# Interleaving the first five shared-expert pairs with the drain iterations of the main token loop

A Trainium2 kernel in raw Bass, reviewed for correctness before it was run.

## The reference

~~~python
import numpy as np
import jax
import jax.numpy as jnp
def _softmax(x, axis=-1):
    return jax.nn.softmax(x, axis=axis)
def _gelu(x):
    return jax.nn.gelu(x, approximate=True)
def _silu(x):
    return jax.nn.silu(x)
def _sigmoid(x):
    return jax.nn.sigmoid(x)
def _layernorm(x, axis=-1, eps=1e-05):
    m = jnp.mean(x, axis=axis, keepdims=True)
    v = jnp.var(x, axis=axis, keepdims=True)
    return (x - m) / jnp.sqrt(v + eps)
def _scatter_add(tgt, idx, src, axis=0):
    return tgt.at[idx].add(src)
def _segment_sum(src, seg, n):
    return jax.ops.segment_sum(src, seg, n)
kernel_name = 'mk_vit_tower_d1_tok_img512_r4_a38f97'
def setup_inputs(seed: int=0):
    np.random.seed(seed)
    _w = jnp.asarray
    def _rec_inputs():
        import jax
        import jax.numpy as jnp
        _rk = jax.random.key(seed)
        x = 7.57192e-06 + 1.00007 * jax.random.normal(jax.random.fold_in(_rk, 1), (128, 64, 64, 3), jnp.float32)
        return x
    x = _rec_inputs()
    def _L0_tok_setup():
        import jax, jax.numpy as jnp
        import numpy as np
        B, H, W, C = (64, 224, 224, 3)
        P, D = (16, 128)
        LN_EPS = 0.001
        def _shift4(x):
            pad = lambda a, spec: jnp.pad(a, spec)
            right = pad(x[:, :, :-1, :], ((0, 0), (0, 0), (1, 0), (0, 0)))
            left = pad(x[:, :, 1:, :], ((0, 0), (0, 0), (0, 1), (0, 0)))
            down = pad(x[:, :-1, :, :], ((0, 0), (1, 0), (0, 0), (0, 0)))
            up = pad(x[:, 1:, :, :], ((0, 0), (0, 1), (0, 0), (0, 0)))
            return [right, left, down, up]
        key = jax.random.key(seed)
        k0, k1, k2 = jax.random.split(key, 3)
        x = jax.random.normal(k0, (B, H, W, C), jnp.float32)
        conv_w = jax.random.normal(k1, (P, P, 5 * C, D), jnp.float32) * 0.02
        conv_b = jnp.zeros((D,), jnp.float32)
        gamma = jnp.ones((D,), jnp.float32)
        beta = jnp.zeros((D,), jnp.float32)
        dense_w = jax.random.normal(k2, (D, D), jnp.float32) * 0.02
        dense_b = jnp.zeros((D,), jnp.float32)
        return {'x': x, 'conv_w': conv_w, 'conv_b': conv_b, 'gamma': gamma, 'beta': beta, 'dense_w': dense_w, 'dense_b': dense_b}
    _L0_tok_all = _L0_tok_setup()
    _L0_tok_in = {k: v for k, v in _L0_tok_all.items() if k in ('conv_w', 'conv_b', 'gamma', 'beta', 'dense_w', 'dense_b')}
    del _L0_tok_all
    def _L0_attn_setup():
        import jax, jax.numpy as jnp
        import numpy as np
        import math
        HEADS = 8
        key = jax.random.key(seed)
        ks = jax.random.split(key, 9)
        B, T, E = (2, 512, 128)
        s = 1.0 / math.sqrt(E)
        return {'x': jax.random.normal(ks[0], (B, T, E), jnp.float32), 'wq': jax.random.normal(ks[1], (E, E), jnp.float32) * s, 'bq': jax.random.normal(ks[2], (E,), jnp.float32) * s, 'wk': jax.random.normal(ks[3], (E, E), jnp.float32) * s, 'bk': jax.random.normal(ks[4], (E,), jnp.float32) * s, 'wv': jax.random.normal(ks[5], (E, E), jnp.float32) * s, 'bv': jax.random.normal(ks[6], (E,), jnp.float32) * s, 'wg': jax.random.normal(ks[7], (E, E), jnp.float32) * s, 'bg': jax.random.normal(ks[8], (E,), jnp.float32) * s}
    _L0_attn_all = _L0_attn_setup()
    _L0_attn_in = {k: v for k, v in _L0_attn_all.items() if k in ('wq', 'bq', 'wk', 'bk', 'wv', 'bv', 'wg', 'bg')}
    del _L0_attn_all
    def _L0_ffn_setup():
        import jax, jax.numpy as jnp
        import numpy as np
        E = 64
        K = 2
        D = 128
        H = 64
        NSH = 2
        ROUTE_SCALE = 2.5
        CAP = 256
        STD = 0.02
        key = jax.random.key(seed)
        ks = jax.random.split(key, 8)
        x = jax.random.normal(ks[0], (4, 512, D), dtype=jnp.float32)
        gate_w = jax.random.normal(ks[1], (E, D), dtype=jnp.float32) * STD
        w1 = jax.random.normal(ks[2], (E, D, H), dtype=jnp.float32) * STD
        w3 = jax.random.normal(ks[3], (E, D, H), dtype=jnp.float32) * STD
        w2 = jax.random.normal(ks[4], (E, H, D), dtype=jnp.float32) * STD
        sw1 = jax.random.normal(ks[5], (D, H * NSH), dtype=jnp.float32) * STD
        sw3 = jax.random.normal(ks[6], (D, H * NSH), dtype=jnp.float32) * STD
        sw2 = jax.random.normal(ks[7], (H * NSH, D), dtype=jnp.float32) * STD
        return {'x': x, 'gate_w': gate_w, 'w1': w1, 'w3': w3, 'w2': w2, 'sw1': sw1, 'sw3': sw3, 'sw2': sw2}
    _L0_ffn_all = _L0_ffn_setup()
    _L0_ffn_in = {k: v for k, v in _L0_ffn_all.items() if k in ('gate_w', 'w1', 'w3', 'w2', 'sw1', 'sw3', 'sw2')}
    del _L0_ffn_all
    return {'x': x, 'L0_tok_conv_w': _L0_tok_in['conv_w'], 'L0_tok_conv_b': _L0_tok_in['conv_b'], 'L0_tok_gamma': _L0_tok_in['gamma'], 'L0_tok_beta': _L0_tok_in['beta'], 'L0_tok_dense_w': _L0_tok_in['dense_w'], 'L0_tok_dense_b': _L0_tok_in['dense_b'], 'L0_attn_wq': _L0_attn_in['wq'], 'L0_attn_bq': _L0_attn_in['bq'], 'L0_attn_wk': _L0_attn_in['wk'], 'L0_attn_bk': _L0_attn_in['bk'], 'L0_attn_wv': _L0_attn_in['wv'], 'L0_attn_bv': _L0_attn_in['bv'], 'L0_attn_wg': _L0_attn_in['wg'], 'L0_attn_bg': _L0_attn_in['bg'], 'L0_ffn_gate_w': _L0_ffn_in['gate_w'], 'L0_ffn_w1': _L0_ffn_in['w1'], 'L0_ffn_w3': _L0_ffn_in['w3'], 'L0_ffn_w2': _L0_ffn_in['w2'], 'L0_ffn_sw1': _L0_ffn_in['sw1'], 'L0_ffn_sw3': _L0_ffn_in['sw3'], 'L0_ffn_sw2': _L0_ffn_in['sw2']}
def reference(x, L0_tok_conv_w, L0_tok_conv_b, L0_tok_gamma, L0_tok_beta, L0_tok_dense_w, L0_tok_dense_b, L0_attn_wq, L0_attn_bq, L0_attn_wk, L0_attn_bk, L0_attn_wv, L0_attn_bv, L0_attn_wg, L0_attn_bg, L0_ffn_gate_w, L0_ffn_w1, L0_ffn_w3, L0_ffn_w2, L0_ffn_sw1, L0_ffn_sw3, L0_ffn_sw2):
    import jax
    import jax.numpy as jnp
    def _L0_tok_ref(x, conv_w, conv_b, gamma, beta, dense_w, dense_b):
        import jax, jax.numpy as jnp
        import numpy as np
        B, H, W, C = (64, 224, 224, 3)
        P, D = (16, 128)
        LN_EPS = 0.001
        def _shift4(x):
            pad = lambda a, spec: jnp.pad(a, spec)
            right = pad(x[:, :, :-1, :], ((0, 0), (0, 0), (1, 0), (0, 0)))
            left = pad(x[:, :, 1:, :], ((0, 0), (0, 0), (0, 1), (0, 0)))
            down = pad(x[:, :-1, :, :], ((0, 0), (1, 0), (0, 0), (0, 0)))
            up = pad(x[:, 1:, :, :], ((0, 0), (0, 1), (0, 0), (0, 0)))
            return [right, left, down, up]
        xs = jnp.concatenate([x, *_shift4(x)], axis=-1)
        y = jax.lax.conv_general_dilated(xs, conv_w, window_strides=(P, P), padding='VALID', dimension_numbers=('NHWC', 'HWIO', 'NHWC')) + conv_b
        y = y.reshape(y.shape[0], -1, D)
        mu = jnp.mean(y, axis=-1, keepdims=True)
        var = jnp.mean(jnp.square(y - mu), axis=-1, keepdims=True)
        y = (y - mu) * jax.lax.rsqrt(var + LN_EPS) * gamma + beta
        return y @ dense_w + dense_b
    def _L0_attn_ref(x, wq, bq, wk, bk, wv, bv, wg, bg):
        import jax, jax.numpy as jnp
        import numpy as np
        import math
        HEADS = 8
        B, T, E = x.shape
        H = HEADS
        D = E // H
        gammas = 1.0 - 2.0 ** (-5.0 - jnp.arange(H, dtype=jnp.float32))
        q = (x @ wq.T + bq).reshape(B, T, H, D)
        k = (x @ wk.T + bk).reshape(B, T, H, D)
        v = (x @ wv.T + bv).reshape(B, T, H, D)
        idx = jnp.arange(T)
        rel = idx[None, :] - idx[:, None]
        decay = jnp.where(rel[None] >= 0, gammas[:, None, None] ** rel[None].astype(jnp.float32), 0.0)
        scores = jnp.einsum('bihd,bjhd->bhij', q, k) / math.sqrt(D)
        scores = scores * decay[None]
        out = jnp.einsum('bhij,bjhd->bihd', scores, v).reshape(B, T, E)
        gate = jax.nn.silu(x @ wg.T + bg)
        return gate * out
    def _L0_ffn_ref(x, gate_w, w1, w3, w2, sw1, sw3, sw2):
        import jax, jax.numpy as jnp
        import numpy as np
        E = 64
        K = 2
        D = 128
        H = 64
        NSH = 2
        ROUTE_SCALE = 2.5
        CAP = 256
        STD = 0.02
        bs, slen, d = x.shape
        xf = x.reshape(-1, d)
        logits = xf @ gate_w.T
        scores = jax.nn.sigmoid(logits.astype(jnp.float32))
        top_scores, top_idx = jax.lax.top_k(scores, K)
        top_scores = top_scores / (top_scores.sum(-1, keepdims=True) + 1e-20)
        top_scores = top_scores * ROUTE_SCALE
        flat_e = top_idx.reshape(-1)
        x_pairs = jnp.repeat(xf, K, axis=0)
        oh = jax.nn.one_hot(flat_e, E, dtype=jnp.int32)
        pos = jnp.take_along_axis(jnp.cumsum(oh, axis=0), flat_e[:, None], axis=1)[:, 0] - 1
        buf = jnp.zeros((E, CAP, d), dtype=xf.dtype).at[flat_e, pos].set(x_pairs, mode='drop')
        h = jax.nn.silu(jnp.einsum('ecd,edh->ech', buf, w1)) * jnp.einsum('ecd,edh->ech', buf, w3)
        y = jnp.einsum('ech,ehd->ecd', h, w2)
        valid = (pos < CAP)[:, None]
        y_pairs = jnp.where(valid, y[flat_e, jnp.minimum(pos, CAP - 1)], 0.0)
        routed = (y_pairs.reshape(-1, K, d) * top_scores[..., None].astype(xf.dtype)).sum(axis=1)
        shared = jax.nn.silu(xf @ sw1) * (xf @ sw3) @ sw2
        return (shared + routed).reshape(bs, slen, d)
    h = _L0_tok_ref(x, L0_tok_conv_w, L0_tok_conv_b, L0_tok_gamma, L0_tok_beta, L0_tok_dense_w, L0_tok_dense_b)
    h = h + _L0_attn_ref(_layernorm(h, axis=-1), L0_attn_wq, L0_attn_bq, L0_attn_wk, L0_attn_bk, L0_attn_wv, L0_attn_bv, L0_attn_wg, L0_attn_bg)
    h = h + _L0_ffn_ref(_layernorm(h, axis=-1), L0_ffn_gate_w, L0_ffn_w1, L0_ffn_w3, L0_ffn_w2, L0_ffn_sw1, L0_ffn_sw3, L0_ffn_sw2)
    return h
_drawn_inputs = setup_inputs
def setup_inputs(seed=0):
    import zlib
    import numpy as np
    out = dict(_drawn_inputs(seed))
    spreads = {'L0_tok_conv_b': (0.0, 0.1),
     'L0_tok_gamma': (1.0, 0.2),
     'L0_tok_beta': (0.0, 0.1),
     'L0_tok_dense_b': (0.0, 0.1)}
    factors = {'L0_ffn_gate_w': 8.0,
     'L0_ffn_w1': 8.0,
     'L0_ffn_w3': 8.0,
     'L0_ffn_w2': 8.0,
     'L0_ffn_sw1': 8.0,
     'L0_ffn_sw3': 8.0,
     'L0_ffn_sw2': 8.0}
    for name, (base, spread) in spreads.items():
        noise = np.random.default_rng([zlib.crc32(name.encode()), seed]).standard_normal(out[name].shape)
        drawn = base * np.exp(spread * noise) if base else spread * noise
        out[name] = jnp.asarray(drawn.astype(out[name].dtype))
    for name, factor in factors.items():
        out[name] = (out[name] * factor).astype(out[name].dtype)
    return out
~~~

## The kernel before

This version passed the check below.

Parts that the change does not touch are left out, as marked.

~~~python
from contextlib import ExitStack
import numpy as np
import concourse.bass as bass
from concourse import mybir
F32 = mybir.dt.float32
BF16 = mybir.dt.bfloat16
I32 = mybir.dt.int32
U32 = mybir.dt.uint32
ALU = mybir.AluOpType
ACT = mybir.ActivationFunctionType
AX = mybir.AxisListType
P = 128
IMAGES, SIDE, CH = 128, 64, 3
PATCH = 16
GRID = SIDE // PATCH
T = GRID * GRID
TOKENS = IMAGES * T
NT = TOKENS // P
TG = 4
NG = NT // TG
GN = TG * P
TS = 2
NS = NT // TS
GB = IMAGES // NG
KP = PATCH * PATCH * CH
NCH = KP // P
NL = 3
HC = NCH // NL
EDGE = PATCH * CH
HEADS = 8
HD = P // HEADS
QM = 4
BP = 32
TB = 64
NTB = P // TB
AVC = QM * TB
NE = 64
TOPK = 2
CAP = 256
HID = 64
BLK = 128
EG = 4
NEG = NE // EG
NOV = 32
NWL = 4
WEX = NE // NWL
LN_TOK, LN = 1e-3, 1e-5
ROUTE_SCALE = 2.5
SLOTS = NE * CAP + NOV * BLK
DROP = SLOTS
ROWS = SLOTS + P
# ... lines 52 to 70 left out
NC_DECAY = HEADS * TB
NC_CONST = 3 * P + 2 * NE + QM + NC_DECAY
def tower(nc, xp, xe, wp, we, sq, w13, w2, vecs, rows, cst, out):
    ctx = ExitStack()
    with ctx:
        def sb(name, shape, dt=F32):
            return ctx.enter_context(nc.sbuf_tensor(name, shape, dt))
        def sem(name):
            return ctx.enter_context(nc.semaphore(name))
        buf = nc.dram_tensor("expert_rows", (ROWS, P), F32, kind="Internal").ap()
        C = sb("C", [P, NC_CONST])
# ... lines 82 to 88 left out
        V = sb("V", [P, 5])
        conv_b, gamma, beta, bq, bk = (V[:, n:n + 1] for n in range(5))
        R = sb("R", [P, 3 * P])
        vg_bias, dense_bias = R[:, 0:2 * P], R[:, 2 * P:3 * P]
        SQ = sb("SQ", [P, 8 * P + NE])
# ... lines 94 to 96 left out
        EW = sb("EW", [P, 2, NE, P])
        late_half = EW[:, 1].rearrange("p e n -> p (e n)")
        WP = late_half[:, 0:NCH * 5 * P].rearrange("p (l s c d) -> p l s c d", l=NL, s=5, c=HC)
        W = sb("W", [P, NCH, P])
        WE = sb("WE", [2 * EDGE, 2, P])
        gdw = sb("gdw", [P, P])
        WD = sb("WD", [P, P])
# ... lines 104 to 112 left out
        FILLR = 16
        fill = late_half[:, NCH * 5 * P:NCH * 5 * P + FILLR * P].rearrange("p (r d) -> p r d", r=FILLR)
        XR = 8
        X = sb("X", [P, 2, NCH, GN])
        XE = sb("XE", [2 * EDGE, 2, 2, GN])
# ... lines 118 to 121 left out
        EPS, VE = sb("EPS", [P, 3]), sb("VE", [P, 3])
        stats = sb("stats", [P, 3, 6])
        MV = sb("MV", [P, 2, 3, 2])
        RS = sb("RS", [P, 2, 3])
        NM = sb("NM", [P, 2, 3])
# ... lines 127 to 130 left out
        ST = sb("ST", [P, 2, HEADS, TB])
# ... lines 132 to 137 left out
        OH = sb("OH", [P, 4, TOPK, NE], BF16)
# ... lines 139 to 146 left out
        NW = 6
        NY = 4
# ... lines 149 to 170 left out
        bank = [ctx.enter_context(nc.psum_tensor(f"bank{n}", [P, 512], F32)) for n in range(5)]
        S = ctx.enter_context(nc.psum_tensor("scores", [P, 2, 512], F32))
        bank += [S[:, 0], S[:, 1], ctx.enter_context(nc.psum_tensor("bank7", [P, 512], F32))]
        CONV, A, TR, QK, VG, S0, S1, O = bank
        XT = A, S1
        GU = bank[2:4]
        Y = bank[4:6]
        SH1, SH3 = CONV[:, 0:TS * P], CONV[:, TS * P:2 * TS * P]
        c_in, decay_in, v_in, r_in, sq_in, we_in = (sem(n) for n in (
            "c_in", "decay_in", "v_in", "r_in", "sq_in", "we_in"))
        wp_in = [sem(f"wp_in{n}") for n in range(NL)]
        x_in = [[sem(f"x_in{n}_{part}") for part in range(NL + 1)] for n in range(2)]
        filled_tile, filled = sem("filled_tile"), sem("filled")
        spare_filled, drop_filled = sem("spare_filled"), sem("drop_filled")
        ones_set = sem("ones_set")
        w_ready, wd_in_ready, wd_ps, wd_ready, cvec_ready, bqm_ready, before_ready = (sem(n) for n in (
            "w_ready", "wd_in_ready", "wd_ps", "wd_ready", "cvec_ready", "bqm_ready", "before_ready"))
        conv_ps, yT_ready = sem("conv_ps"), sem("yT_ready")
        y_ps, ystat, h_ready, hstat, rs_ready, nm_ready, bvg_ready = (sem(n) for n in (
            "y_ps", "ystat", "h_ready", "hstat", "rs_ready", "nm_ready", "bvg_ready"))
        xn_ready, turned, xT_ready = sem("xn_ready"), sem("turned"), sem("xT_ready")
        qk_ps, vg_ps, qk_ready, vg_ready, g_ready = (sem(n) for n in (
            "qk_ps", "vg_ps", "qk_ready", "vg_ready", "g_ready"))
        s_ps, st_ready, av_ps, av_read, h2stat, h2_ready = (sem(n) for n in (
            "s_ps", "st_ready", "av_ps", "av_read", "h2stat", "h2_ready"))
        xf_ready, lg_ps, th_ready, oh_ready = (sem(n) for n in (
            "xf_ready", "lg_ps", "th_ready", "oh_ready"))
        acc_ready, pos_ps, pos_read, slot_ready = (sem(n) for n in (
            "acc_ready", "pos_ps", "pos_read", "slot_ready"))
        sent = [sem(f"sent{n}") for n in range(XR)]
        dve_step, pool_step = sem("dve_step"), sem("pool_step")
        count_ps, list_ready = sem("count_ps"), sem("list_ready")
        xb_in = [sem(f"xb_in{n}") for n in range(NW + 1)]
        w13_in, w2_in = [sem(f"w13_in{n}") for n in range(NWL)], [sem(f"w2_in{n}") for n in range(NWL)]
        ow_in = sem("ow_in")
        xbT_ps, xbT_ready, gu_ps, gs_ready, hT_ready, ey_ps, ys_ready = (sem(n) for n in (
            "xbT_ps", "xbT_ready", "gu_ps", "gs_ready", "hT_ready", "ey_ps", "ys_ready"))
        put, put_over, put_late = [sem(f"put{n}") for n in range(NY)], sem("put_over"), sem("put_late")
        sh_ps, shg_ready, shT_ready, so_ps, so_ready = (sem(n) for n in (
            "sh_ps", "shg_ready", "shT_ready", "so_ps", "so_ready"))
        pr_in = [sem(f"pr_in{n}") for n in range(NS)]
        fin_ready, stored = sem("fin_ready"), sem("stored")
        block = ctx.enter_context(nc.Block())
        NB = NEG + 1
        OVER = NEG - NY
        def group(i):
            return i if i < OVER else i - 1
        def loaded(i):
            return (NW, EG) if i == OVER else (group(i) % NW, group(i) // NW + 1)
        def run_before(g):
            return g + 1 if g < OVER else g + 2
        def stores(i):
            return len(range(i % NY, min(i, OVER), NY))
        MORE = NOV // EG - 1
        LAST = NT + 5
        FIRST2, LAST2 = 1, NT + 3
        def turns(i):
            return min(max(i - FIRST2 + 1, 0), LAST2 - FIRST2 + 1)
        FILLS = NE * CAP // P // FILLR
        SPARES = NOV * BLK // P // FILLR
        PACE = 6
        assert FILLS * FILLR * P == NE * CAP and SPARES * FILLR * P == NOV * BLK
        def first_blocks(g):
            return buf[g * EG * CAP:(g + 1) * EG * CAP].rearrange("(e s) w -> s e w", e=EG)[0:BLK]
        @block.sync
        def _(sp):
            def load_group(g):
                if g >= 2:
                    sp.wait_ge(conv_ps, g - 1)
                for n in range(NL):
                    if g == 0:
                        sp.dma_start(WP[:, n], wp[n]).then_inc(wp_in[n], 16)
                    sp.dma_start(X[:, g % 2, n * HC:(n + 1) * HC], xp[g, :, n * HC:(n + 1) * HC]
                                 ).then_inc(x_in[g % 2][n], 16)
                sp.dma_start(XE[:, g % 2], xe[g]).then_inc(x_in[g % 2][NL], 16)
            load_group(0)
            sp.dma_start(WE[:, :, :], we.rearrange("(c k) d -> k c d", k=2 * EDGE)).then_inc(we_in, 16)
            sp.dma_start(V[:, :], vecs).then_inc(v_in, 16)
            sp.dma_start(SQ[:, :], sq).then_inc(sq_in, 16)
            sp.dma_start(C[:, 0:NC_CONST - NC_DECAY], cst[:, 0:NC_CONST - NC_DECAY]).then_inc(c_in, 16)
            sp.dma_start(R[:, :], rows.partition_broadcast(P)).then_inc(r_in, 16)
            load_group(1)
            sp.dma_start(decay, cst[:, NC_CONST - NC_DECAY:]).then_inc(decay_in, 16)
            sp.wait_ge(filled_tile, 1)
            sp.dma_start(buf[SLOTS:ROWS], fill[:, 0]).then_inc(drop_filled, 16)
            main = buf[0:NE * CAP].rearrange("(p r) w -> p r w", p=P)
            spare = buf[NE * CAP:SLOTS].rearrange("(p r) w -> p r w", p=P)
            for n in range(FILLS):
                if n == 3:
                    load_group(2)
                sp.dma_start(main[:, n * FILLR:(n + 1) * FILLR], fill[:, :, :]).then_inc(filled, 16)
            load_group(3)
            for n in range(SPARES):
                sp.wait_ge(y_ps, PACE + n)
                sp.dma_start(spare[:, n * FILLR:(n + 1) * FILLR], fill[:, :, :]).then_inc(spare_filled, 16)
            def load_weights():
                for n in range(NWL):
                    c = slice(n * WEX, (n + 1) * WEX)
                    sp.wait_ge(y_ps, PACE + SPARES + n)
                    sp.dma_start(EW[:, 0, c], w13[c].rearrange("e d n -> d e n")).then_inc(w13_in[n], 16)
                sp.wait_ge(w_ready, NL)
                sp.wait_ge(filled, 16 * FILLS)
# ... lines 273 to 318 left out
            ov = out.rearrange("(t p) d -> p t d", p=P)
            for p in range(NS):
                sp.wait_ge(fin_ready, p + 1)
                sp.dma_start(ov[:, p * TS:(p + 1) * TS], h[:, p * TS:(p + 1) * TS]).then_inc(stored, 16)
            sp.wait_ge(stored, 16 * NS)
        @block.tensor
        def _(pe):
# ... lines 326 to 396 left out
            def places(t):
                pe.wait_ge(oh_ready, t + 1)
                if t == 0:
                    pe.wait_ge(before_ready, 1)
                    pe.wait_ge(ones_set, 1)
                pe.wait_ge(acc_ready, t + 1)
                if t >= 1:
                    pe.wait_ge(pos_read, t)
                for k in range(TOPK):
                    nc.tensor.matmul(O[:, 0:NE], before[:, :], OH[:, t % 4, k], start=(k == 0), stop=False)
                nc.tensor.matmul(O[:, 0:NE], ones[:, :], acc[:, t % 3], start=False, stop=True).then_inc(pos_ps, 1)
            def logits(t):
                pe.wait_ge(xT_ready, turns(t + 4))
                nc.tensor.matmul(TR[:, 0:NE], x2T[:, t], gw, start=True, stop=True).then_inc(lg_ps, 1)
            def shared_up(p):
                pe.wait_ge(xT_ready, turns(TS * (p + 1) + 3))
                if p == 0:
                    pe.wait_ge(yT_ready, NG)
                else:
                    pe.wait_ge(so_ready, p)
                x = x2T[:, p * TS:(p + 1) * TS].rearrange("p t n -> p (t n)")
                nc.tensor.matmul(SH1, s1, x, start=True, stop=True)
                nc.tensor.matmul(SH3, s3, x, start=True, stop=True).then_inc(sh_ps, 1)
            def shared_down(p):
                pe.wait_ge(shT_ready, p + 1)
                for n in range(TS):
                    mm = nc.tensor.matmul(SH1[:, n * P:(n + 1) * P], shT[:, n], s2, start=True, stop=True)
                mm.then_inc(so_ps, 1)
            for j in range(NCH + 2):
                conv(0, j)
            pe.wait_ge(c_in, 16)
            pe.wait_ge(sq_in, 16)
            pe.wait_ge(wd_in_ready, 1)
            nc.tensor.matmul(QK[:, 0:P], center, gdw[:, :], start=True, stop=True)
            nc.tensor.matmul(VG[:, 0:P], betab[:, :], dw, start=True, stop=True).then_inc(wd_ps, 1)
            pe.wait_ge(wd_ready, 1)
            pe.wait_ge(cvec_ready, 1)
            def conv_step(i, n):
                g, j = (i + 1) // TG + 1, 2 * ((i + 1) % TG) + n
                if i == 0:
                    conv(g, n)
                if g < NG:
                    conv(g, j)
            embed(0)
            for i in range(LAST):
                conv_step(i, 0)
                if 0 <= i - 3 < NT:
                    attend(i - 3)
                if i + 1 < NT:
                    embed(i + 1)
                if 0 <= i - 5 < NT:
                    places(i - 5)
                if 0 <= i - 2 < NT:
                    scores(i - 2)
                if FIRST2 <= i <= LAST2:
                    turn(i)
                conv_step(i, 1)
                if 0 <= i - 4 < NT:
                    logits(i - 4)
                if 0 <= i - 1 < NT:
                    project(i - 1)
            pe.wait_ge(acc_ready, NT + 1)
            pe.wait_ge(pos_read, NT)
            nc.tensor.matmul(O[:, 0:NE], ones[:, :], acc[:, NT % 3], start=True, stop=True).then_inc(count_ps, 1)
            def turn_rows(q, u, v=0, first=False, back=2):
                if not first:
                    pe.wait_ge(xbT_ready, q - back + 1)
                for e in range(EG):
                    mm = nc.tensor.transpose(XT[u][:, e * BLK:(e + 1) * BLK], xb[:, v, e], ident)
                mm.then_inc(xbT_ps, 1)
            def gate_up(q, u, w, first=False, back=2):
                if not first:
                    pe.wait_ge(hT_ready, q - back + 1)
                pe.wait_ge(xbT_ready, q + 1)
                for e in range(EG):
                    mm = nc.tensor.matmul(GU[u][:, e * BLK:(e + 1) * BLK], w[:, e], xbT[:, u, e],
                                          start=True, stop=True)
                mm.then_inc(gu_ps, 1)
            def down(q, u, w, first=False, back=2):
                if not first:
                    pe.wait_ge(ys_ready, q - back + 1)
                pe.wait_ge(hT_ready, q + 1)
                for e in range(EG):
                    mm = nc.tensor.matmul(Y[u][:, e * P:(e + 1) * P], hT[HID:P, u, e], w[HID:P, e],
                                          start=True, stop=True)
                mm.then_inc(ey_ps, 1)
            for i in range(NB + 2):
                if i < NB:
                    v, uses = loaded(i)
                    pe.wait_ge(xb_in[v], 16 * uses)
                    turn_rows(i, i % 2, v, first=i < 2)
                if 0 <= i - 1 < NB:
                    q = i - 1
                    if q == OVER:
                        pe.wait_ge(ow_in, 32 * EG)
                        gate_up(q, q % 2, w13o)
                    else:
                        g = group(q)
                        pe.wait_ge(w13_in[g * EG // WEX], 16)
                        gate_up(q, q % 2, EW[:, 0, g * EG:(g + 1) * EG], first=q < 2)
                if 0 <= i - 2 < NB:
                    q = i - 2
                    if q == OVER:
                        down(q, q % 2, w2o)
                    else:
                        g = group(q)
                        pe.wait_ge(w2_in[g * EG // WEX], 16)
                        down(q, q % 2, EW[:, 1, g * EG:(g + 1) * EG], first=q < 2)
            for p in range(NS):
                shared_up(p)
                shared_down(p)
            more = pe.value_load(ovn[0:1, 0:1], min_val=0, max_val=NOV // EG - 1)
            for n in range(MORE):
                with pe.If(more > n):
                    pe.wait_ge(xb_in[NW], 16 * EG * (n + 2))
                    pe.wait_ge(ow_in, 32 * EG * (n + 2))
                    turn_rows(n + NB, 0, NW, back=1)
                    gate_up(n + NB, 0, w13o, back=1)
                    down(n + NB, 0, w2o, back=1)
        @block.scalar
        def _(act):
            def evac_y(g):
                act.wait_ge(conv_ps, g + 1)
                if g == 0:
                    act.wait_ge(v_in, 16)
                if g >= 2:
                    act.wait_ge(y_ps, TG * (g - 1))
                nc.scalar.activation(yT[:, g % 2].rearrange("d (b p) -> d b p", p=T),
                                     CONV[:, :].rearrange("d (p b) -> d b p", p=T),
                                     ACT.Identity, bias=conv_b).then_inc(yT_ready, 1)
            def evac_turned(i):
                act.wait_ge(turned, turns(i))
                a, f = 0 <= i - 1 < NT, 0 <= i - 4 < NT
                if a and i - 3 >= 0:
                    act.wait_ge(vg_ps, i - 2)
                if a and f:
                    first, second = i - 4, NT + (i - 1) % 2
                    out, src = xT[:, first:second + 1:second - first], TR[:, 0:2 * P].rearrange("p (k n) -> p k n", k=2)
                elif a:
                    out, src = xnT[:, (i - 1) % 2], TR[:, P:2 * P]
                else:
                    out, src = x2T[:, i - 4], TR[:, 0:P]
                nc.scalar.activation(out, src, ACT.Copy).then_inc(xT_ready, 1)
            def norm_h(t):
                act.wait_ge(nm_ready, t + 2)
                if t >= 2:
                    act.wait_ge(turned, turns(t - 1))
                b = (t + 1) % 2
                nc.scalar.activation(xn[:, t % 2], h[:, t], ACT.Identity, bias=NM[:, b, 1:2], scale=RS[:, b, 1:2]
                                     ).then_inc(xn_ready, 1)
            def norm_h2(t):
                act.wait_ge(nm_ready, t + 5)
                if t >= XR:
                    act.wait_ge(sent[t % XR], 16 * TOPK * (t // XR))
                    act.wait_ge(turned, turns(t - XR + 4))
                b = t % 2
                nc.scalar.activation(xrow[:, t % XR], h[:, t], ACT.Identity, bias=NM[:, b, 2:3], scale=RS[:, b, 2:3]
                                     ).then_inc(xf_ready, 1)
            def evac_qk(t):
                act.wait_ge(qk_ps, t + 1)
                if t == 0:
                    act.wait_ge(bqm_ready, 1)
                if t >= 2:
                    act.wait_ge(s_ps, t - 1)
                for m in range(QM):
                    nc.scalar.activation(qm[:, t % 2, m], QK[:, 0:P], ACT.Identity,
                                         bias=bqm[:, m:m + 1], scale=head[:, m:m + 1])
                nc.scalar.activation(kT[:, t % 2], QK[:, P:2 * P], ACT.Identity, bias=bk).then_inc(qk_ready, 1)
            def evac_vg(t):
                act.wait_ge(vg_ps, t + 1)
                if t >= 4:
                    act.wait_ge(av_ps, t - 3)
                    act.wait_ge(av_read, t - 3)
                nc.scalar.activation(vg[:, t % 4, 0:P], VG[:, 0:P], ACT.Copy).then_inc(vg_ready, 1)
                nc.scalar.activation(vg[:, t % 4, P:2 * P], VG[:, P:2 * P], ACT.Silu).then_inc(g_ready, 1)
            def tanhs(t):
                act.wait_ge(lg_ps, t + 1)
                if t >= 2:
                    act.wait_ge(oh_ready, t - 1)
                nc.scalar.activation(th[:, t % 2], TR[:, 0:NE], ACT.Tanh, scale=0.5).then_inc(th_ready, 1)
            def shared_gate(p):
                act.wait_ge(sh_ps, p + 1)
                if p >= 1:
                    act.wait_ge(shT_ready, p)
                nc.scalar.activation(shg[:, :], SH1, ACT.Silu).then_inc(shg_ready, 1)
            evac_y(0)
            act.wait_ge(wd_ps, 1)
            nc.scalar.activation(WD[:, :], QK[:, 0:P], ACT.Copy).then_inc(wd_ready, 1)
            for i in range(LAST):
                if 0 <= i - 4 < NT:
                    norm_h2(i - 4)
                if 0 <= i - 1 < NT:
                    norm_h(i - 1)
                if FIRST2 <= i <= LAST2:
                    evac_turned(i)
                if 0 <= i - 4 < NT:
                    tanhs(i - 4)
                if i % TG == 2 and i // TG + 1 < NG:
                    evac_y(i // TG + 1)
                if 0 <= i - 1 < NT:
                    evac_qk(i - 1)
                    evac_vg(i - 1)
            def evac_rows(q, u, v=0, first=False, back=2):
                act.wait_ge(xbT_ps, q + 1)
                if not first:
                    act.wait_ge(gu_ps, q - back + 1)
                nc.scalar.activation(xbT[:, u].rearrange("p e s -> p (e s)"), XT[u][:, :], ACT.Copy
                                     ).then_inc(xbT_ready, 1)
            def gate(q, u, v=0, first=False, back=2):
                act.wait_ge(gu_ps, q + 1)
                if not first:
                    act.wait_ge(hT_ready, q - back + 1)
                nc.scalar.activation(gs[HID:P, u], GU[u][0:HID, :], ACT.Silu).then_inc(gs_ready, 1)
            for i in range(NB + 1):
                if i < NB:
                    evac_rows(i, i % 2, first=i < 2)
                if 0 <= i - 1 < NB:
                    gate(i - 1, (i - 1) % 2, first=i - 1 < 2)
            for p in range(NS):
                shared_gate(p)
            more = act.value_load(ovn[0:1, 0:1], min_val=0, max_val=NOV // EG - 1)
            for n in range(MORE):
                with act.If(more > n):
                    evac_rows(n + NB, 0, back=1)
                    gate(n + NB, 0, back=1)
        @block.vector
        def _(dve):
            steps = [0]
            def own(ins):
                steps[0] += 1
                ins.then_inc(dve_step, 1)
                dve.wait_ge(dve_step, steps[0])
            for n in range(NL):
                dve.wait_ge(wp_in[n], 16)
                c = slice(n * HC, (n + 1) * HC)
                own(nc.vector.tensor_tensor(W[:, c], WP[:, n, 0], WP[:, n, 1], ALU.add))
                for s in range(2, 5):
                    ins = nc.vector.tensor_tensor(W[:, c], W[:, c], WP[:, n, s], ALU.add)
                    if s == 4:
                        ins.then_inc(w_ready, 1)
                    else:
                        own(ins)
            dve.wait_ge(v_in, 16)
            dve.wait_ge(sq_in, 16)
            nc.vector.tensor_scalar(gdw[:, :], dw, gamma, None, ALU.mult)
            nc.vector.tensor_copy(betab[:, :], beta.to_broadcast([P, P])).then_inc(wd_in_ready, 1)
            dve.wait_ge(c_in, 16)
            nc.vector.tensor_copy(before[:, :], before_f).then_inc(before_ready, 1)
            nc.vector.tensor_scalar(bqm[:, :], head, bq, None, ALU.mult).then_inc(bqm_ready, 1)
            dve.wait_ge(r_in, 16)
            dve.wait_ge(wd_ps, 1)
            nc.vector.tensor_tensor(cvec[:, :], VG[:, 0:P], dense_bias, ALU.add).then_inc(cvec_ready, 1)
            def step(ins):
                steps[0] += 1
                ins.then_inc(dve_step, 1)
                return steps[0]
            def y_stats(t):
                dve.wait_ge(y_ps, t + 1)
                if t == 0:
                    dve.wait_ge(ones_set, 1)
                s = step(nc.vector.bn_stats(stats[:, 0], A[:, 0:P]))
                dve.wait_ge(dve_step, s)
                nc.vector.bn_aggr(MV[:, t % 2, 0], stats[:, 0]).then_inc(ystat, 1)
            def choose(t):
                dve.wait_ge(th_ready, t + 1)
# ... lines 662 to 699 left out
                                               op0=ALU.mult, op1=ALU.max).then_inc(slot_ready, 1)
            def embedded(t):
                dve.wait_ge(rs_ready, t + 1)
                if t == 0:
                    dve.wait_ge(cvec_ready, 1)
                nc.vector.scalar_tensor_tensor(out=h[:, t], in0=A[:, P:2 * P], scalar=RS[:, t % 2, 0:1],
                                               in1=cvec[:, :], op0=ALU.mult, op1=ALU.add).then_inc(h_ready, 1)
                dve.wait_ge(h_ready, t + 1)
                s = step(nc.vector.bn_stats(stats[:, 1], h[:, t]))
                dve.wait_ge(dve_step, s)
                nc.vector.bn_aggr(MV[:, (t + 1) % 2, 1], stats[:, 1]).then_inc(hstat, 1)
            def decay_scores(t):
                dve.wait_ge(s_ps, t + 1)
                if t == 0:
                    dve.wait_ge(decay_in, 16)
                if t >= 2:
                    dve.wait_ge(av_ps, t - 1)
                nc.vector.tensor_tensor(
                    ST[:, t % 2].rearrange("p (n m) i -> p n (m i)", m=QM), S[:, :, 0:QM * TB],
                    decay.rearrange("p (n f) -> p n f", n=2), ALU.mult).then_inc(st_ready, 1)
            def shared_hidden(p):
                dve.wait_ge(shg_ready, p + 1)
                if p >= 1:
                    dve.wait_ge(so_ps, p)
                nc.vector.tensor_tensor(shT[:, :].rearrange("p t n -> p (t n)"), SH3, shg[:, :],
                                        ALU.mult).then_inc(shT_ready, 1)
            def shared_add(p):
                dve.wait_ge(so_ps, p + 1)
                hp = h[:, p * TS:(p + 1) * TS].rearrange("p t n -> p (t n)")
                nc.vector.tensor_tensor(hp, SH1, hp, ALU.add).then_inc(so_ready, 1)
            y_stats(0)
            for i in range(LAST):
                if 0 <= i - 3 < NT:
                    decay_scores(i - 3)
                if 0 <= i - 5 < NT:
                    choose(i - 5)
                if i < NT:
                    embedded(i)
                if 0 <= i - 3 < NT:
                    gated(i - 3)
                if i + 1 < NT:
                    y_stats(i + 1)
                if 0 <= i - 3 < NT:
                    attended(i - 3)
                if 0 <= i - 5 < NT:
                    place(i - 5)
            dve.wait_ge(count_ps, 1)
            own(nc.vector.scalar_tensor_tensor(out=ovw[:, :], in0=expert, scalar=-float(CAP), in1=O[:, 0:NE],
                                               op0=ALU.mult, op1=ALU.add))
            own(nc.vector.scalar_tensor_tensor(out=ovv[:, :], in0=ovw[:, :], scalar=BLK + 0.5, in1=left,
                                               op0=ALU.is_gt, op1=ALU.mult))
            for n in range(NOV // 8):
                src, dst = (ovv, ovw) if n % 2 == 0 else (ovw, ovv)
                own(nc.vector.max(ovl[:, 8 * n:8 * n + 8], src[:, :]))
                if n < NOV // 8 - 1:
                    own(nc.vector.match_replace(dst[:, :], ovl[:, 8 * n:8 * n + 8], src[:, :], 0.0))
            own(nc.vector.tensor_scalar(ovf[:, :], ovl[:, :], -1.0, float(NE), ALU.mult, ALU.add))
            nc.vector.tensor_scalar(ovm[:, :], ovl[:, :], 0.5, None, ALU.is_gt)
            own(nc.vector.tensor_scalar(ova[:, :], expert[:, 0:NOV], -1.0, -float(BLK), ALU.add, ALU.mult))
            own(nc.vector.tensor_tensor(ovm[:, :], ovm[:, :], ova[:, :], ALU.mult))
            own(nc.vector.scalar_tensor_tensor(out=ovm[:, :], in0=expert[:, 0:NOV], scalar=float(BLK),
                                               in1=ovm[:, :], op0=ALU.mult, op1=ALU.add))
            nc.vector.scalar_tensor_tensor(out=ovrow[:, :], in0=ovf[:, :], scalar=float(CAP),
                                           in1=ovm[:, :], op0=ALU.mult, op1=ALU.add)
            nc.vector.tensor_scalar(ovexp[:, :], ovf[:, :], float(NE - 1), None, ALU.min)
            own(nc.vector.tensor_scalar(ovc[:, :], ovl[:, ::EG], 0.5, None, ALU.is_gt))
            own(nc.vector.tensor_reduce(ovs[:, :], ovc[:, 1:], AX.X, ALU.add))
            nc.vector.tensor_copy(ovn[:, :], ovs[:, :]).then_inc(list_ready, 1)
            chosen = top[:, :, 0:TOPK]
            own(nc.vector.tensor_scalar(chosen, chosen, 0.5, 0.5, ALU.mult, ALU.add))
            own(nc.vector.scalar_tensor_tensor(out=ssum[:, :, :], in0=top[:, :, 0:1], scalar=1e-20,
                                               in1=top[:, :, 1:2], op0=ALU.add, op1=ALU.add))
            own(nc.vector.reciprocal(srec[:, :, :], ssum[:, :, :]))
            own(nc.vector.scalar_tensor_tensor(out=pw[:, :, :], in0=chosen, scalar=ROUTE_SCALE,
                                               in1=srec[:, :, :].broadcast_to([P, NT, TOPK]),
                                               op0=ALU.mult, op1=ALU.mult))
            own(nc.vector.scalar_tensor_tensor(out=pw[:, :, :], in0=over[:, :, :], scalar=0.5, in1=pw[:, :, :],
                                               op0=ALU.is_lt, op1=ALU.mult))
            def hidden(q, u, v=0, first=False, back=2):
                dve.wait_ge(gs_ready, q + 1)
                if not first:
                    dve.wait_ge(ey_ps, q - back + 1)
                nc.vector.tensor_tensor(hT[HID:P, u].rearrange("p e s -> p (e s)"), GU[u][HID:P, :],
                                        gs[HID:P, u], ALU.mult).then_inc(hT_ready, 1)
            def evac_out(q, u):
                dve.wait_ge(ey_ps, q + 1)
                z = q % NY if q < NB else 0
                if q >= NY:
                    dve.wait_ge(put[z], 16 * (stores(q) if q < NB else stores(NY * NB)))
                if q >= NB:
                    dve.wait_ge(put_late, 16 * (NB - 1 - OVER))
                if q >= NB or q == OVER + NY:
                    dve.wait_ge(put_over, 16 * EG * max(q - NB + 1, 1))
                nc.vector.tensor_copy(ys[:, z].rearrange("p e n -> p (e n)"), Y[u][:, :]).then_inc(ys_ready, 1)
            for i in range(NB + 2):
                if 0 <= i - 1 < NB:
                    hidden(i - 1, (i - 1) % 2, first=i - 1 < 2)
                if 0 <= i - 2 < NB:
                    evac_out(i - 2, (i - 2) % 2)
            for p in range(NS):
                shared_hidden(p)
                shared_add(p)
            more = dve.value_load(ovn[0:1, 0:1], min_val=0, max_val=NOV // EG - 1)
            for n in range(MORE):
                with dve.If(more > n):
                    hidden(n + NB, 0, back=1)
                    evac_out(n + NB, 0)
            for p in range(NS):
                dve.wait_ge(pr_in[p], 16 * TOPK * TS)
                dve.wait_ge(so_ready, p + 1)
                for k in range(TOPK):
                    for t in range(p * TS, (p + 1) * TS):
                        ins = nc.vector.scalar_tensor_tensor(out=h[:, t], in0=pr[:, t, k], scalar=pw[:, t, k:k + 1],
                                                             in1=h[:, t], op0=ALU.mult, op1=ALU.add)
                        if k < TOPK - 1:
                            last = step(ins)
                    if k < TOPK - 1:
                        dve.wait_ge(dve_step, last)
                ins.then_inc(fin_ready, 1)
        @block.gpsimd
        def _(pool):
            steps = [0]
            def own(ins):
                steps[0] += 1
                ins.then_inc(pool_step, 1)
                pool.wait_ge(pool_step, steps[0])
            pool.memset(fill[:, :, :], 0.0).then_inc(filled_tile, 1)
            pool.memset(mhalf[:, :], -0.5)
            pool.memset(MV[:, :, :, :], 1.0)
            pool.memset(EPS[:, 0:1], LN_TOK)
            pool.memset(EPS[:, 1:3], LN)
            own(pool.memset(ones[:, :], 1.0))
            pool.sem_inc(ones_set, 1)
            pool.wait_ge(c_in, 16)
            pool.tensor_scalar(acc[:, 0], expert, CAP / P, None, ALU.mult).then_inc(acc_ready, 1)
            pool.memset(bvg[:, :], 0.0)
            pool.wait_ge(r_in, 16)
            own(pool.tensor_copy(bpart[:, 0], vg_bias))
            own(pool.tensor_tensor(brest[:, 0], vg_bias, bpart[:, 0], ALU.subtract))
            own(pool.tensor_copy(bpart[:, 1], brest[:, 0]))
            own(pool.tensor_tensor(brest[:, 1], brest[:, 0], bpart[:, 1], ALU.subtract))
            own(pool.tensor_copy(bpart[:, 2], brest[:, 1]))
            for n in range(3):
                own(pool.tensor_copy(bvg[n * BP:n * BP + 1], bpart[n * BP:n * BP + 1, n]))
            pool.sem_inc(bvg_ready, 1)
            def rstd(i):
# ... lines 846 to 871 left out
            def send(t, k):
# ... lines 873 to 877 left out
                pool.indirect_dma_start(
                    buf, bass.IndirectOffsetOnAxis(ap=slots[:, k, t:t + 1], axis=0),
                    xrow[:, t % XR], None).then_inc(sent[t % XR], 16)
            for i in range(LAST):
                if i <= LAST2:
                    rstd(i)
# ... lines 884 to 907 left out
def kernel(x, L0_tok_conv_w, L0_tok_conv_b, L0_tok_gamma, L0_tok_beta, L0_tok_dense_w, L0_tok_dense_b,
# ... lines 909 to 940 left out
    for name, a in (("xp", xp), ("xe", xe), ("wp", wp), ("we", we), ("sq", sq), ("w13", w13),
# ... lines 942 to 944 left out
        args.append(nc.dram_tensor(name, a.shape, mybir.dt.from_np(a.dtype), kind="ExternalInput").ap())
    res = nc.dram_tensor("out", (TOKENS, P), F32, kind="ExternalOutput").ap()
# ... lines 947 to 950 left out
~~~

## The change

The shared-expert FFN used to run for all eight token pairs after the routed experts. This version moves the first `EARLY = LAST - NT` = 5 pairs into iterations 16 to 20 of the main loop, where the embedding and convolution stages have run out of work and the CONV bank is free. Each such iteration starts one pair (`shared_up`, `shared_gate`, `shared_hidden`) and finishes the previous one (`shared_down`, `shared_add`). The remaining three pairs stay after the routed experts, with the same semaphores and buffers.

~~~diff
--- before.py
+++ after.py
@@ -222,8 +222,9 @@
         def stores(i):
             return len(range(i % NY, min(i, OVER), NY))
         MORE = NOV // EG - 1
         LAST = NT + 5
+        EARLY = LAST - NT
         FIRST2, LAST2 = 1, NT + 3
         def turns(i):
             return min(max(i - FIRST2 + 1, 0), LAST2 - FIRST2 + 1)
         FILLS = NE * CAP // P // FILLR
@@ -439,10 +440,14 @@
                     conv(g, j)
             embed(0)
             for i in range(LAST):
                 conv_step(i, 0)
+                if i > NT:
+                    shared_down(i - 1 - NT)
                 if 0 <= i - 3 < NT:
                     attend(i - 3)
+                if i >= NT:
+                    shared_up(i - NT)
                 if i + 1 < NT:
                     embed(i + 1)
                 if 0 <= i - 5 < NT:
                     places(i - 5)
@@ -454,8 +459,9 @@
                 if 0 <= i - 4 < NT:
                     logits(i - 4)
                 if 0 <= i - 1 < NT:
                     project(i - 1)
+            shared_down(EARLY - 1)
             pe.wait_ge(acc_ready, NT + 1)
             pe.wait_ge(pos_read, NT)
             nc.tensor.matmul(O[:, 0:NE], ones[:, :], acc[:, NT % 3], start=True, stop=True).then_inc(count_ps, 1)
             def turn_rows(q, u, v=0, first=False, back=2):
@@ -501,9 +507,9 @@
                     else:
                         g = group(q)
                         pe.wait_ge(w2_in[g * EG // WEX], 16)
                         down(q, q % 2, EW[:, 1, g * EG:(g + 1) * EG], first=q < 2)
-            for p in range(NS):
+            for p in range(EARLY, NS):
                 shared_up(p)
                 shared_down(p)
             more = pe.value_load(ovn[0:1, 0:1], min_val=0, max_val=NOV // EG - 1)
             for n in range(MORE):
@@ -595,8 +601,10 @@
                     evac_y(i // TG + 1)
                 if 0 <= i - 1 < NT:
                     evac_qk(i - 1)
                     evac_vg(i - 1)
+                if i >= NT:
+                    shared_gate(i - NT)
             def evac_rows(q, u, v=0, first=False, back=2):
                 act.wait_ge(xbT_ps, q + 1)
                 if not first:
                     act.wait_ge(gu_ps, q - back + 1)
@@ -611,9 +619,9 @@
                 if i < NB:
                     evac_rows(i, i % 2, first=i < 2)
                 if 0 <= i - 1 < NB:
                     gate(i - 1, (i - 1) % 2, first=i - 1 < 2)
-            for p in range(NS):
+            for p in range(EARLY, NS):
                 shared_gate(p)
             more = act.value_load(ovn[0:1, 0:1], min_val=0, max_val=NOV // EG - 1)
             for n in range(MORE):
                 with act.If(more > n):
@@ -742,8 +750,13 @@
                 if 0 <= i - 3 < NT:
                     attended(i - 3)
                 if 0 <= i - 5 < NT:
                     place(i - 5)
+                if i > NT:
+                    shared_add(i - 1 - NT)
+                if i >= NT:
+                    shared_hidden(i - NT)
+            shared_add(EARLY - 1)
             dve.wait_ge(count_ps, 1)
             own(nc.vector.scalar_tensor_tensor(out=ovw[:, :], in0=expert, scalar=-float(CAP), in1=O[:, 0:NE],
                                                op0=ALU.mult, op1=ALU.add))
             own(nc.vector.scalar_tensor_tensor(out=ovv[:, :], in0=ovw[:, :], scalar=BLK + 0.5, in1=left,
@@ -795,9 +808,9 @@
                 if 0 <= i - 1 < NB:
                     hidden(i - 1, (i - 1) % 2, first=i - 1 < 2)
                 if 0 <= i - 2 < NB:
                     evac_out(i - 2, (i - 2) % 2)
-            for p in range(NS):
+            for p in range(EARLY, NS):
                 shared_hidden(p)
                 shared_add(p)
             more = dve.value_load(ovn[0:1, 0:1], min_val=0, max_val=NOV // EG - 1)
             for n in range(MORE):
~~~

## The check

The check is the build for the chip, then a run in the instruction-level simulator with its race detector on. The run must end, and the outputs must be finite and agree with the reference within bounds. The ways it can end:

A. it passes
B. a data race: two accesses to the same memory (SBUF, PSUM or DRAM) that nothing orders, a PSUM bank conflict among them
C. a semaphore race: a wait that different increments can meet, or an increment or clear that is not ordered with a wait and can change what the wait sees
D. deadlock or hang: instructions wait on each other for ever, whether the build finds the cycle, the simulator stops, or the run times out
E. NaN or inf turns up in an output or on the way
F. wrong values: finite, but they differ from the reference by more than the check allows
G. a read of memory that was never written or still holds another tile's data, or an access out of bounds
H. the build refuses the kernel: no space, an operand or instruction that the hardware rules do not allow, or a check of the builder such as low-precision accumulation
I. the chip stops the program with an error

## The review, before the run

Constants: NT = 16, LAST = 21, EARLY = 5, NS = 8. The new calls run at i = 16..20 with p = i - 16.

**Order of waits across PE and DVE (least trusted).** In iteration i, PE issues `shared_down(i-17)`, `attend(i-3)`, `shared_up(i-16)`, then `places(i-5)`, `scores`, `turn`, `logits` and `project`. DVE issues `decay_scores(i-3)`, `choose(i-5)`, `gated(i-3)`, `attended(i-3)`, `place(i-5)`, then `shared_add(i-17)` and `shared_hidden(i-16)`.

At i = 16, p = 0, `shared_up(0)` waits only for `yT_ready` >= 4 and `xT_ready` >= 5, both long met. PE goes on to `places(11)`, DVE completes `place(11)`, ACT runs `shared_gate(0)`, and DVE runs `shared_hidden(0)`.

At i = 17, `shared_down(0)` has its `shT_ready` >= 1 from DVE's iteration 16. `attend(14)` depends on `decay_scores(14)`, which is first in DVE's iteration. Then `shared_up(1)` executes `pe.wait_ge(so_ready, p)` with p = 1. The only first increment of `so_ready` is in `shared_add(0)`, the second-to-last call of DVE's iteration 17.

Before that call DVE must finish `place(12)`. The body of `place` is not shown, but it has to consume the position counts that `places(12)` leaves in `O[:, 0:NE]`. `places(t)` signals them with `pos_ps`, and demands `pos_read` >= t before reusing the bank. ACT has no such read, and GpSimd cannot reach PSUM (Trainium skill, PSUM page), so the reader is DVE. `choose(12)` cannot be that reader, because it supplies `oh_ready` to the same `places(12)`. So `place(12)` needs `pos_ps` >= 13.

The thirteenth `pos_ps` comes from `places(12)`, which sits behind `shared_up(1)` in PE's in-order stream. The cycle is PE `so_ready` >= 1 → DVE `shared_add(0)` → DVE `place(12)` → `pos_ps` >= 13 → PE `places(12)` → behind PE's wait. No other engine increments either semaphore. ACT then stalls in `evac_turned(17)`, since `turn(17)` is also behind PE's wait.

The old tail had no such cycle, because by then every `place` was complete. Running `shared_add` before `place` on DVE, or `shared_up` after `places` on PE, would break it.

**CONV bank.** The last convolution step is at i = 10, and `evac_y(3)` gives `yT_ready` = 4 before `shared_up(0)` writes. `shared_down` overwrites SH1 only after `shT_ready`, which follows both ACT's read of SH1 and DVE's read of SH3. The next `shared_up` waits for `so_ready`. Safe, with no bank conflict visible.

**x2T.** Pair p needs turns up to i = 2p+5. `turns(TS*(p+1)+3)` is 5, 7, 9, 11, 13, all available by iteration 16 + p. Safe.

**h.** `shared_add(p)` updates tiles 2p and 2p+1 in place. `norm_h2` for both has finished, through `xf_ready`, the transpose, `xT_ready` and `so_ps`. The final accumulation still waits for `so_ready` >= p+1. Safe.

**shg and shT.** `shared_gate(p)` waits `shT_ready` >= p, and `shared_hidden(p)` waits `so_ps` >= p. Safe, provided the hidden declarations do not alias a buffer live in the main loop.

**Counts.** Each engine runs p = 0..4 early and 5..7 late, so every semaphore still reaches 8. `shared_down(4)` and `shared_add(4)` follow the loop. The new calls do not touch the `dve_step` count.

**Weights, shapes, numerics.** `sq_in` is awaited by PE before the loop. Operands and dtypes are unchanged, and the `so_ready` wait keeps the additions into h in a fixed order.

Chances: A 4%, B 3%, C 1%, D 89%, E 0.5%, F 1%, G 0.5%, H 0.5%, I 0.5%.

Forecast: D

## The result

The version deadlocked.

~~~text
DeadlockException: Deadlock detected!
simulate(): machine quiescent with 19 timeline(s) still parked — deadlock:
  core 0 I-118: parked on SemWait { wait: SyncWait { sync_type: semaphore, id: 164, ant_name: Some("sent4"), wait_mode: sem_ge_imm, wait_value: Some(64), wait_reg: None }, receive_overhead_ns: 0 }
  core 0 I-2548: parked on DeviceAcquire { device: Engine { engine: PE, component: WAIT_STAGE }, role: OTHER, parts: DeviceParts { mask: 65535, mode: 0 } }
  core 0 I-2548: parked on SemWait { wait: SyncWait { sync_type: semaphore, id: 205, ant_name: Some("so_ready"), wait_mode: sem_ge_imm, wait_value: Some(1), wait_reg: None }, receive_overhead_ns: 29 }
  core 0 I-2549: parked on DeviceAcquire { device: Engine { engine: PE, component: WAIT_STAGE }, role: OTHER, parts: DeviceParts { mask: 65535, mode: 0 } }
  core 0 I-2552: parked on DeviceAcquire { device: Engine { engine: PE, component: WAIT_STAGE }, role: OTHER, parts: DeviceParts { mask: 65535, mode: 0 } }
  core 0 I-3537: parked on SemWait { wait: SyncWait { sync_type: semaphore, id: 139, ant_name: Some("turned"), wait_mode: sem_ge_imm, wait_value: Some(17), wait_reg: None }, receive_overhead_ns: 8 }
  core 0 I-3539: parked on DeviceAcquire { device: Engine { engine: Activation, component: WAIT_STAGE }, role: OTHER, parts: DeviceParts { mask: 65535, mode: 0 } }
  core 0 I-4386: parked on SemWait { wait: SyncWait { sync_type: semaphore, id: 157, ant_name: Some("pos_ps"), wait_mode: sem_ge_imm, wait_value: Some(13), wait_reg: None }, receive_overhead_ns: 7 }
  core 0 I-4388: parked on DeviceAcquire { device: Engine { engine: DVE, component: WAIT_STAGE }, role: OTHER, parts: DeviceParts { mask: 65535, mode: 0 } }
  core 0 I-4390: parked on DeviceAcquire { device: Engine { engine: DVE, component: WAIT_STAGE }, role: OTHER, parts: DeviceParts { mask: 65535, mode: 0 } }
  core 0 I-4392: parked on DeviceAcquire { device: Engine { engine: DVE, component: WAIT_STAGE }, role: OTHER, parts: DeviceParts { mask: 65535, mode: 0 } }
  core 0 I-4394: parked on DeviceAcquire { device: Engine { engine: DVE, component: WAIT_STAGE }, role: OTHER, parts: DeviceParts { mask: 65535, mode: 0 } }
  core 0 I-4396: parked on DeviceAcquire { device: Engine { engine: DVE, component: WAIT_STAGE }, role: OTHER, parts: DeviceParts { mask: 65535, mode: 0 } }
  core 0 I-5228: parked on SemWait { wait: SyncWait { sync_type: semaphore, id: 155, ant_name: Some("oh_ready"), wait_mode: sem_ge_imm, wait_value: Some(14), wait_reg: None }, receive_overhead_ns: 8 }
  Core 0: PE waits for DVE, DVE waits for PE.
[cut]
~~~

## The repair

A later version passed the same check. Against the failing version:

~~~diff
--- before.py
+++ after.py
@@ -739,26 +739,26 @@
             for i in range(LAST):
                 if 0 <= i - 3 < NT:
                     decay_scores(i - 3)
                 if 0 <= i - 5 < NT:
                     choose(i - 5)
                 if i < NT:
                     embedded(i)
                 if 0 <= i - 3 < NT:
                     gated(i - 3)
+                if i > NT:
+                    shared_add(i - 1 - NT)
                 if i + 1 < NT:
                     y_stats(i + 1)
                 if 0 <= i - 3 < NT:
                     attended(i - 3)
                 if 0 <= i - 5 < NT:
                     place(i - 5)
-                if i > NT:
-                    shared_add(i - 1 - NT)
                 if i >= NT:
                     shared_hidden(i - NT)
             shared_add(EARLY - 1)
             dve.wait_ge(count_ps, 1)
             own(nc.vector.scalar_tensor_tensor(out=ovw[:, :], in0=expert, scalar=-float(CAP), in1=O[:, 0:NE],
                                                op0=ALU.mult, op1=ALU.add))
             own(nc.vector.scalar_tensor_tensor(out=ovv[:, :], in0=ovw[:, :], scalar=BLK + 0.5, in1=left,
                                                op0=ALU.is_gt, op1=ALU.mult))
             for n in range(NOV // 8):
~~~

## Which parts matter

Each of these was run through the same check:

- only the part of the repair at lines 748 to 748 (from `if i + 1 < NT:`) of the failing version: failed with a data race ("PsumBankConflict: PSUM bank conflict (core 0): Activation READ(bank0) and the earlier DVE READ(bank0) both use PSUM bank 0, partitions 0-31, and nothing orders them: the earlier instruction is DVE instruction #294 and engine Activation is only synchronized with DVE instructions through #285. Two engines may not access one 2048-byte PSUM bank within the same 32-partition quadrant at the same time, reads included and whether or not their bytes overlap (here partitions 0-127 on DVE and 0-127 on Activation): the bank is one single-ported RAM per partition an")
- only the part of the repair at lines 754 to 755 (from `if i > NT:`) of the failing version: deadlocked, as before

## Why

The cycle closes in loop trip i = 17 (NT = 16), between PE and DVE.

PE, in code order:
- `shared_down(i - 1 - NT)` = `shared_down(0)`
- `attend(14)`
- `shared_up(i - NT)` = `shared_up(1)`. Since p is not 0 it runs `pe.wait_ge(so_ready, p)` with p = 1. **This is PE's waiter.**
- `places(12)`, the next call that runs (`embed` is skipped at this trip). It gives the thirteenth `pos_ps`, one per tile from t = 0. **This is what DVE needs.**

DVE, in code order:
- `decay_scores(14)`, `choose(12)`, `gated(14)`, `attended(14)`
- `place(i - 5)` = `place(12)`. Its body is left out, but the tool shows a wait on `pos_ps` for 13, which is t + 1 for t = 12. **This is DVE's waiter.**
- `shared_add(0)`, the first call that increments `so_ready`. **This is what PE needs.**

So PE waits at `shared_up(1)` for `shared_add(0)`, which sits behind `place(12)` on DVE. DVE waits at `place(12)` for `places(12)`, which sits behind `shared_up(1)` on PE. Trip 16 was free of this: `shared_up(0)` takes the p == 0 branch and does not wait on `so_ready`.

The message agrees: `so_ready` 1, `pos_ps` 13, and "PE waits for DVE, DVE waits for PE." The other parked waits are victims:
- `turned` 17 is `turns(17)` = 17 in ACT's `evac_turned(17)`. PE's `turn(17)` is behind its stuck wait.
- `oh_ready` 14 is one more than tile 12's count and belongs to tile 13, which DVE reaches only in trip 18.
- `sent4` 64 is 16 × TOPK × 2, the sends of tiles 4 and 12. That waiter is in lines left out.

In the version before, all shared pairs came after the loop, when every `place` was done, so no cycle existed.

**The repair.** It moves `shared_add(i - 1 - NT)` above `attended` and `place` on DVE. In trip 17 `shared_add(0)` now needs `so_ps` 1 from `shared_down(0)`, which PE issues before `shared_up(1)`. The waits printed for the calls ahead of it on DVE lead back only to earlier PE work: `decay_scores(14)` needs `scores(14)`, from PE's trip 16, and `choose(12)` needs `tanhs(12)`, which needs `logits(12)` from that trip. The rest of `choose` and the body of `gated` are left out. `so_ready` then reaches 1, PE passes `shared_up(1)`, `places(12)` runs, and `place(12)` gets its count. This breaks the cycle itself, and the whole repair passed.

**The parts.** Both halves are needed.
- The deletion alone leaves no in-loop `shared_add`. `so_ready` stays 0 in the loop, and the run deadlocked as before.
- The insertion alone calls `shared_add` twice in each trip from 17 on. The first call releases `shared_up(1)`. The second reads `SH1` with no order against ACT's `shared_gate(1)`, which also reads `SH1`. Bank 0 is CONV, and the tool reported a DVE read against an ACT read there. ACT's later read of that bank needs a `shared_up` past its `so_ready` wait, so the cycle was already broken. The message does not name the calls, so the pair is inferred.

The position relative to `y_stats` does not matter: `if i + 1 < NT` is false whenever `i > NT`. `attended(14)` appears not to be part of the cycle either, if it waits on `attend(14)`, which precedes `shared_up(1)` on PE. Placing `shared_add` between `attended` and `place`, or `shared_up` after `places` on PE, should also work; neither was run.

## On a chip

It would hang on a chip too, whatever the timing: the Trainium skill's overview says each engine runs its own instruction stream and synchronises only through semaphores, and neither of these two counts can ever arrive. Its page on debugging hangs lists an unsatisfiable set of semaphore waits as a cause, so the run would be expected to end in an execute timeout. No chip run is shown.

## The review in hindsight

The review was right in both letter and mechanism. The deciding step was to write out trip 17 for PE and DVE side by side and ask what stands before `shared_add(0)`: "Before that call DVE must finish `place(12)`". With `place` left out, it found the `pos_ps` wait by elimination, from who can read PSUM and from `choose(12)` feeding `oh_ready`. The tool confirmed the value 13.

Its prediction of the stall in `evac_turned(17)` matches `turned` 17 exactly. The first of its two suggested remedies, `shared_add` before `place`, is what the repair does; the second was not run. Its count of "the thirteenth `pos_ps`" and of "`so_ready` >= 1" both appear in the message. No real flaw shows.

## What to carry to other kernels

When work moves from a tail into a pipelined loop, write each engine's calls for one trip in code order, and check that no engine waits for a signal issued later by an engine that is itself waiting on something behind that first wait. A wait that was harmless once the loop had finished can close a cycle inside it. Start the count at the first trip where the new wait really applies, here the second pair. When fixing by moving a call, delete the old one as well: the duplicate here brought a bank conflict.
